# A change to a kernel

A Trainium2 kernel in raw Bass. Each change is traced through the code before it is run; then its result is given, and at the end why.

## The inputs

From the reference program:

~~~python
kernel_name = 'mk_perceiver_d1_seqx_r4_2d76fa'
~~~

The reference program's inputs, by name, type and shape:

~~~text
x: float32 [64, 32, 256]
ctx_1024: float32 [64, 257, 256]
L0_xattn_w_q: float32 [256, 1024]
L0_xattn_w_k: float32 [256, 1024]
L0_xattn_w_v: float32 [256, 1024]
L0_xattn_w_o: float32 [1024, 256]
L0_attn_Wq: float32 [256, 256]
L0_attn_Wk: float32 [256, 256]
L0_attn_Wv: float32 [256, 256]
L0_attn_Wo: float32 [256, 256]
L0_attn_bo: float32 [256]
L0_ffn_w_gate: float32 [704, 256]
L0_ffn_w_up: float32 [704, 256]
L0_ffn_w_down: float32 [256, 704]
~~~

## The kernel

This version passes the check below. Parts that the changes do not touch are left out, as marked.

~~~python
from collections import namedtuple
from contextlib import ExitStack, contextmanager
import concourse.bass as bass
from concourse import mybir
P = 128
ALU = mybir.AluOpType
ACT = mybir.ActivationFunctionType
F32 = mybir.dt.float32
U32 = mybir.dt.uint32
BF16 = mybir.dt.bfloat16
AX_X = mybir.AxisListType.X
LN_EPS = 1e-5
# ... lines 13 to 21 left out
class Chain:
    def __init__(self, eng, sem, per_tile):
        self.eng, self.sem, self.per_tile = eng, sem, per_tile
    def begin(self, tile):
# ... lines 26 to 38 left out
def perceiver_layer(nc, x, ctx_1024, xw_q, xw_k, xw_v, xw_o, sw_q, sw_k, sw_v, sw_o, sb_o,
                    w_gate, w_up, w_down, out):
    B, SQ, D = x.shape
    SK = ctx_1024.shape[1]
    XI = xw_q.shape[1]
    F = w_gate.shape[0]
# ... lines 45 to 47 left out
    T = N // P
    BT = P // SQ
    KD = D // P
    XP = XI // P
    FC = -(-F // P)
# ... lines 53 to 62 left out
    with ExitStack() as ctx:
# ... lines 64 to 67 left out
        banks = ctx.enter_context(nc.psum_tensor("bank", [P, 8, 512], F32))
        bank = [banks[:, i, :] for i in range(4)]
# ... lines 70 to 73 left out
        ident = sb("ident", [P, P])
# ... lines 75 to 89 left out
        xall = sb("xall", [P, T, D])
# ... lines 91 to 98 left out
        n_xn = sb("n_xn", [P, D])
        n_xnT = sb("n_xnT", [P, KD, P])
# ... lines 101 to 121 left out
        f_out, f_out_late = sb("f_out", [P, D]), sb("f_out_late", [P, D])
# ... lines 123 to 139 left out
        for at, dst in ((w_gate_at, wgT), (w_up_at, wuT)):
# ... lines 141 to 145 left out
        for c0 in range(0, FC, 2):
# ... lines 147 to 166 left out
        def statistics(part, step):
# ... lines 168 to 171 left out
            nc.vector.tensor_scalar(n_ve[:, t0:t1], n_mv[:, t0:t1, 1], LN_EPS, None, ALU.add).then_inc(s_n_ve, 1)
# ... lines 173 to 193 left out
        def turn_over(n, out):
            for _ in range(n):
                nc.tensor.matmul(out, ident[:], ident[:], start=True, stop=True)
        def cross_attention():
            with ExitStack() as st1:
# ... lines 199 to 242 left out
                s_s, s_sh, s_e, s_p = sem("scores"), sem("shifted"), sem("exp_ready"), sem("probsT_ready")
                s_o, s_oc = sem("out_ready"), sem("oT_ready")
# ... lines 245 to 257 left out
                def sp_program(sp):
                    def load_rows(part):
                        t0, t1 = PARTS[part]
                        sp.dma_start(xall[:, t0:t1, :], x_dram[:, t0:t1, :]).then_inc(s_x[part], 16)
# ... lines 262 to 288 left out
                    for at, w in ((w_gate_at, w_gate), (w_up_at, w_up)):
                        dst = w_raw[:, at:at + FC * D].rearrange("p (c d) -> p c d", c=FC)
                        sp.dma_start(dst[:, 0:FC - 1, :],
                                     w[0:(FC - 1) * P, :].rearrange("(c p) d -> p c d", p=P)).then_inc(s_w, 16)
                        sp.dma_start(dst[0:FR, FC - 1, :], w[(FC - 1) * P:F, :]).then_inc(s_w, 16)
# ... lines 294 to 309 left out
                def pool_program(pool, rest):
# ... lines 311 to 322 left out
                    def blanks():
# ... lines 324 to 331 left out
                        nc.gpsimd.memset(wdT[:, FC - 1, :], 0.0).then_inc(s_clear, 1)
# ... lines 333 to 369 left out
                def pe_program(pe, rest):
                    def turn(t):
                        pe.wait_ge(s_xn, t + 1)
                        for k in range(KD):
                            last = nc.tensor.transpose(bank[1][:, k * P:(k + 1) * P], xn[:, k * P:(k + 1) * P],
                                                       ident[:])
                        if isinstance(t, int) and t < NAT:
                            pe.wait_ge(s_c0[0 if t == 0 else 1], 16 * BT)
                            for k in range(KD):
                                last = nc.tensor.transpose(bank[1][:, (KD + k) * P:(KD + k + 1) * P],
                                                           c_first[:, t, k * P:(k + 1) * P], ident[:])
                        last.then_inc(s_t, 1)
                    def project_q(t):
                        if not (isinstance(t, int) and t == 0):
                            pe.wait_ge(s_x1, t)
                        for j in range(XP):
                            for k in range(KD):
                                last = nc.tensor.matmul(bank67[:, j // 4, (j % 4) * P:(j % 4 + 1) * P],
                                                        xwq[:, k, j * P:(j + 1) * P], xcT[:, k, :],
                                                        start=(k == 0), stop=(k == KD - 1))
                        last.then_inc(s_q, 1)
                    def project_k(t):
                        pe.wait_ge(s_tc, t + 1)
                        for j in range(XP):
                            for k in range(KD):
                                last = nc.tensor.matmul(bank[2 + j // 4][:, (j % 4) * P:(j % 4 + 1) * P],
                                                        xwk[:, k, j * P:(j + 1) * P], xcT[:, KD + k, :],
                                                        start=(k == 0), stop=(k == KD - 1))
                        last.then_inc(s_k, 1)
                    def scores(t):
                        pe.wait_ge(s_qc, t + 1)
                        pe.wait_ge(s_kc, t + 1)
                        pe.wait_ge(s_kca, t + 1)
                        for j in range(XP):
                            for b in range(BT):
                                last = nc.tensor.matmul(bank[0][b * SQ:(b + 1) * SQ, j * 2 * SQ:(j + 1) * 2 * SQ],
                                                        qT[:, j, b * SQ:(b + 1) * SQ],
                                                        kb[:, j, b].rearrange("p h k -> p (h k)"),
                                                        start=True, stop=True, tile_position=(0, b * SQ))
                        last.then_inc(s_s, 1)
                    def project_v(t, last_o):
                        if last_o is not None:
                            pe.wait_ge(s_oc, last_o)
                        for half in range(2):
                            for k in range(KD):
                                last = nc.tensor.matmul(bank45[:, half, :], xcT[:, KD + k, :],
                                                        xwv[:, k, half * 512:(half + 1) * 512],
                                                        start=(k == 0), stop=(k == KD - 1))
                        last.then_inc(s_v, 1)
                    def weigh(t, spread):
                        pe.wait_ge(s_p, t + 1)
                        pe.wait_ge(s_vc, t + 1)
                        if spread is not None:
                            pe.wait_ge(s_kc, spread + 1)
                            pe.wait_ge(s_kca, spread + 1)
                        for h in range(H):
                            j, half = h // 2, (h % 2) * XD
                            for b in range(BT):
                                rows = slice(b * SQ, (b + 1) * SQ)
                                last = nc.tensor.matmul(bank2345[half:half + XD, b, j * SQ:(j + 1) * SQ],
                                                        v[rows, h * XD:(h + 1) * XD], pT[rows, h, :],
                                                        start=True, stop=True, tile_position=(b * SQ, half))
                        last.then_inc(s_o, 1)
                    def output(t):
                        pe.wait_ge(s_oc, t + 1)
                        for j in range(XP):
                            last = nc.tensor.matmul(bank67[:, 0, 0:D], oT[:, j].rearrange("p b q -> p (b q)"),
                                                    xwo[:, j, :], start=(j == 0), stop=(j == XP - 1))
                        last.then_inc(s_y, 1)
# ... lines 439 to 443 left out
                    project_k(0)
                    pe.wait_ge(s_qw, 16)
                    project_q(0)
                    pe.wait_ge(s_const_ready, 1)
                    pe.wait_ge(s_wabs, 2)
                    for j in range(XP):
                        last = nc.tensor.matmul(bank[1][:, j:j + 1], wk_abs[:, 0, j * P:(j + 1) * P], ones[:, 0:1],
                                                start=True, stop=True)
                    last.then_inc(s_col, 1)
                    scores(0)
                    pe.wait_ge(s_vw, 16)
                    project_v(0, None)
# ... lines 456 to 471 stand in the diff
                            parts, rows, width, dst = groups[n]
                            if n >= len(wt_bank):
                                pe.wait_ge(s_wtc, n + 1 - len(wt_bank))
                            for src, m, r, col in parts:
# ... lines 476 to 498 stand in the diff
                    pe.wait_ge(s_reach, 1)
# ... lines 500 to 502 left out
                    output(T - 1)
                    rest.turn_o(0)
                    rest.project_v(1, None)
                    rest.scores(1)
                    pe.wait_ge(s_tops, 1)
                    for i in range(2):
                        last = nc.tensor.transpose(bank45[0:1, 1, i * P:(i + 1) * P], tops[:, i:i + 1], ident[:])
                    last.then_inc(s_topsall, 1)
                    rest.output(0)
# ... lines 512 to 521 left out
                def act_program(act, rest):
                    def turned(src):
                        return src.rearrange("p (k n) -> p k n", n=P)
                    def copy_xc(t):
                        act.wait_ge(s_t, t + 1)
                        if isinstance(t, int) and t < NAT:
                            nc.scalar.copy(xcT[:], turned(bank[1][:])).then_inc(s_tc, 1)
                        else:
                            nc.scalar.copy(xcT[:, 0:KD, :], turned(bank[1][:, 0:D])).then_inc(s_tc, 1)
                    def copy_q(t):
                        act.wait_ge(s_q, t + 1)
                        act.wait_ge(s_qu, t + 1)
                        nc.scalar.copy(qT[:].rearrange("p (a j) n -> p a (j n)", a=2), bank67[:]).then_inc(s_qc, 1)
                    def exp(t):
                        act.wait_ge(s_sh, t + 1)
                        nc.scalar.activation(pr[:], pr[:], ACT.Exp).then_inc(s_e, 1)
                    def copy_v(t):
                        act.wait_ge(s_v, t + 1)
                        nc.scalar.copy(v[:].rearrange("p (a n) -> p a n", a=2), bank45[:]).then_inc(s_vc, 1)
                    def copy_o(t):
                        act.wait_ge(s_o, t + 1)
                        nc.scalar.copy(oT[:].rearrange("p j b q -> p b j q"),
                                       bank2345[:, :, 0:XP * SQ].rearrange("p b (j q) -> p b j q", q=SQ))\
                            .then_inc(s_oc, 1)
# ... lines 546 to 570 left out
                    for part, (t0, t1) in enumerate(KPARTS):
                        with act.Fori(t0 - 2, t1 - 2) as t:
                            spread_k(t + 1)
                            copy_q(t + 1)
                            copy_o(t)
                            exp(t + 1)
                            copy_v(t + 1)
                            copy_keys(t + 2, part + 1)
                            copy_xc(t + 2)
                    def copy_weights(n0, n1):
                        for n in range(n0, n1):
                            parts, rows, width, dst = groups[n]
                            act.wait_ge(s_wt, n + 1)
# ... lines 584 to 601 stand in the diff
                    rest.normalise_n(2)
                    copy_weights(0, 3)
                    rest.exp(1)
                    copy_weights(3, 6)
                    rest.copy_xn(2)
                    rest.grid_x(0)
                    rest.copy_qk(2)
                    copy_weights(6, len(groups))
                    rest.copy_v(2)
                    rest.copy_oT(1)
                def dve_program(dve, rest):
                    def tile_of(buf, t):
                        return buf[:, bass.ds(t, 1), :].rearrange("p o d -> p (o d)")
# ... lines 615 to 624 left out
                    def softmax_shift(t):
# ... lines 626 to 631 left out
                        nc.vector.tensor_tensor(pr[:], pr[:], pm[:].unsqueeze(2).to_broadcast([P, H, SQ]),
                                                ALU.subtract).then_inc(s_sh, 1)
# ... lines 634 to 639 left out
                    def watch_context(t):
                        dve.wait_ge(s_sl, 16 * t + 16)
                        slab_step.begin(t)
                        nc.vector.tensor_reduce(c_red[:], slab[:], AX_X, ALU.max,
                                                apply_absolute_value=True).then_inc(s_slu, 1)
                        dve.wait_ge(s_slu, t + 1)
                        slab_step(nc.vector.tensor_tensor(tops[:, 0:1], tops[:, 0:1], c_red[:], ALU.max))
                        slab_step.end()
# ... lines 648 to 655 left out
                    def add_residual(t):
                        dve.wait_ge(s_y, t + 1)
                        nc.vector.tensor_tensor(tile_of(xall, t), bank67[:, 0, 0:D], tile_of(xall, t),
                                                ALU.add).then_inc(s_x1, 1)
                    def take_stats(t):
                        dve.wait_ge(s_x1, t + 2)
                        nc.vector.bn_stats(n_stats[:, bass.ds(t, 1), :].rearrange("p o e -> p (o e)"), tile_of(xall, t))\
                            .then_inc(s_n_st, 1)
# ... lines 664 to 681 left out
                    def tile_step(t, residual, context, rows, spread, slice_):
# ... lines 683 to 722 left out
                    nc.vector.tensor_copy(reach[:], bank[1][:, 0:XP]).then_inc(s_colc, 1)
# ... lines 724 to 751 left out
                    take_stats(T - 3)
                    spread_k(T - 1)
                    step.end()
                    watch_context(T - 2)
                    step.begin(T - 1)
# ... lines 757 to 760 left out
                    step.end()
                    fin = Chain(dve, s_fin, 5)
# ... lines 763 to 774 stand in the diff
                    dve.sem_inc(s_tops, 1)
                    add_residual(T - 1)
                    take_stats(T - 1)
# ... lines 778 to 792 left out
        def all_keys():
            with ExitStack() as st1:
# ... lines 795 to 816 left out
                sc = psb("scores", [P, 2, SK])
# ... lines 818 to 837 left out
                s_oc = sem("g_oT_ready")
# ... lines 839 to 848 left out
                def sp_program(sp):
                    sp.dma_start(xall[:], x_dram).then_inc(s_xl, 16)
# ... lines 851 to 868 left out
                def pe_program(pe):
# ... lines 870 to 879 left out
                    with pe.Fori(0, B) as b:
# ... lines 881 to 913 left out
                        def scores(g):
                            for r in range(HG):
                                h = g * HG + r
                                last = nc.tensor.matmul(bank[1 + g % 2][r * SQ:(r + 1) * SQ, 0:SK], qz[:, h, :],
                                                        kT[:, h // 2, :], start=True, stop=True,
                                                        tile_position=(0, r * SQ))
                            last.then_inc(s_s, 1)
# ... lines 921 to 941 left out
                        pe.wait_ge(s_oc, b + 1)
# ... lines 943 to 947 left out
                def act_program(act):
# ... lines 949 to 955 left out
                    with act.Fori(0, B) as b:
                        act.wait_ge(s_ct, b + 2)
                        nc.scalar.copy(ctxT[:], keys[:, :, 0:SK]).then_inc(s_cc, 1)
                        for n in range(NKV):
                            act.wait_ge(s_kv, b * NKV + n + 1)
                            if n < XP:
                                nc.scalar.copy(kT[:, n, :], bank45[:, n % 2, 0:SK]).then_inc(s_kvc, 1)
# ... lines 963 to 978 left out
                        nc.scalar.copy(oT[:], bank67[:, 0, 0:XP * SQ].rearrange("p (j q) -> p j q", j=XP))\
                            .then_inc(s_oc, 1)
                        act.wait_ge(s_y, b + 1)
                        act.wait_ge(s_yd, 16 * b + 16)
                        nc.scalar.copy(y[:], bank67[0:SQ, 1, 0:D]).then_inc(s_yc, 1)
                    act.wait_ge(s_n_shift, 3)
                def dve_program(dve):
# ... lines 986 to 994 left out
                    nc.vector.tensor_scalar(ve[:], mv[:, :, 1], LN_EPS, None, ALU.add).then_inc(s_ve, 1)
# ... lines 996 to 1005 left out
                    with dve.Fori(0, B) as b:
                        step.begin(b)
                        dve.wait_ge(s_q, b + 1)
                        for half in range(2):
                            rows = slice(half * XD, (half + 1) * XD)
                            nc.vector.tensor_copy(
                                qz[rows, :, :].rearrange("p (j o) q -> p o j q", o=2)[:, half],
                                bank[0][rows, 0:XP * SQ].rearrange("p (j q) -> p j q", j=XP)).then_inc(s_qc, 1)
# ... lines 1014 to 1027 left out
                    nc.vector.tensor_tensor(xall[:].rearrange("p t d -> p (t d)"),
                                            xall[:].rearrange("p t d -> p (t d)"),
                                            xnT[:].rearrange("p k n -> p (k n)"), ALU.add).then_inc(s_x1, 1)
                    dve.wait_ge(s_x1, 1)
                    for t in range(T):
                        last = nc.vector.bn_stats(n_stats[:, t, :], xall[:, t, :])
# ... lines 1034 to 1036 left out
                    n_step.begin(2)
                    statistics(2, n_step)
                    shifts(dve, 2)
# ... lines 1040 to 1048 stand in the diff
            s_n_xn = sem("n_xn_ready")
            s_n_xt, s_n_xc = sem("n_xn_turned"), sem("n_xnT_ready")
# ... lines 1051 to 1065 left out
            s_f_d, s_f_out, s_stored = sem("f_down"), sem("f_out_ready"), sem("out_stored")
            s_late, s_l_f = sem("late_f_dve_steps"), sem("last_f_dve_steps")
            s_l_hg, s_l_hq = sem("last_h_grid_begun"), sem("last_hq_begun")
            s_l_ht, s_l_hc = sem("last_hq_turned"), sem("last_hqT_ready")
            s_l_d, s_l_out, s_l_stored = sem("last_down"), sem("last_out_ready"), sem("last_out_stored")
# ... lines 1071 to 1082 left out
            down_bank, late_down_bank = bank45[:, 1, 2 * P:2 * P + D], bank[3][:, 0:D]
            def sp_parts(sp, at):
                def steps():
                    sp.sem_inc(s_stored, 16)
                    with sp.Fori(at, at + T - 2) as t:
                        sp.wait_ge(s_f_out, t + 2)
                        sp.dma_start(out_dram[:, bass.ds(t - at, 1), :].rearrange("p o d -> p (o d)"),
                                     f_out[:]).then_inc(s_stored, 16)
                    if at == 0:
                        mark(sp)
                    sp.wait_ge(s_f_out, at + T)
                    sp.dma_start(out_dram[:, T - 2, :], f_out_late[:]).then_inc(s_stored, 16)
                def last():
                    sp.wait_ge(s_l_out, 1)
                    sp.dma_start(out_dram[:, T - 1, :], f_out[:]).then_inc(s_l_stored, 16)
                    sp.wait_ge(s_stored, 16 * T)
                    sp.wait_ge(s_l_stored, 16)
                def settle():
                    sp.wait_ge(s_f_hq, at + T)
                    sp.wait_ge(s_f_out, at + T)
                    sp.wait_ge(s_stored, 16 * (at + T))
                return SpParts(steps, last, settle)
            def pool_parts(pool, at):
# ... lines 1106 to 1116 left out
                def residual(t):
                    pool.wait_ge(s_x2, t + 1)
                    nc.gpsimd.tensor_tensor(a_res[:], xall[:, bass.ds(t - at, 1), :].rearrange("p o d -> p (o d)"),
                                            bo_rows[:], ALU.add).then_inc(s_a_res, 1)
# ... lines 1121 to 1134 left out
            def pe_parts(pe, at):
                def scores(t, first=2):
                    score_bank = score_banks(first)
                    for g in range(RG):
                        if g == 1:
                            pe.wait_ge(s_a_kb, t + 1)
                            pe.wait_ge(s_a_qc, t + 1)
                        nc.tensor.matmul(score_bank[:, g, :], causal_rows[:].rearrange("p b q -> p (b q)"),
                                         key_copies[:, 0:GH, :].rearrange("p h k -> p (h k)"),
                                         start=True, stop=False)
                    for j in range(KD):
                        for b in range(BT):
                            for g in range(RG):
                                rows = slice(g * RR, (g + 1) * RR)
                                last = nc.tensor.matmul(
                                    score_bank[b * SQ:(b + 1) * SQ, g, j * RH * SQ:(j + 1) * RH * SQ],
                                    a_qT[rows, j, b * SQ:(b + 1) * SQ],
                                    a_kb[rows, j, b].rearrange("p h k -> p (h k)"),
                                    start=False, stop=(j == KD - 1), tile_position=(g * RR, b * SQ))
                    last.then_inc(s_a_s, 1)
                def turn_h(t, shifted, turned):
                    if shifted is not None:
                        pe.wait_ge(s_a_sh, shifted)
                    if turned is not None:
                        pe.wait_ge(s_n_xc, turned)
                    pe.wait_ge(s_f_hq, t + 1)
                    turn_hidden(s_f_ht)
                def turn_hidden(done, c0=0, c1=FC):
                    for c in range(c0, c1):
                        m = P if c < FC - 1 else FR
# ... lines 1165 to 1178 stand in the diff
                    pe.wait_ge(s_f_hc, t + 1)
                    pe.wait_ge(s_f_out, t + 1)
# ... lines 1181 to 1195 stand in the diff
                        pe.wait_ge(s_a_vc, t + 3)
                    pe.wait_ge(s_f_xq, t + 1)
                    for k in range(KD):
                        last = nc.tensor.transpose(into[:, k * P:(k + 1) * P], f_xq[:, k * P:(k + 1) * P], ident[:])
                    last.then_inc(s_f_xt, 1)
                def multiply_x(w, dst, done):
                    for k in range(KD):
                        for c0, c1 in ((0, 512), (512, F)):
                            last = nc.tensor.matmul(dst[:, c0 // 512, 0:c1 - c0], f_xqT[:, k, :],
                                                    w[:, k, c0:c1], start=(k == 0), stop=(k == KD - 1))
                    last.then_inc(done, 1)
                def gate(t, added):
# ... lines 1208 to 1212 left out
                    if added is not None:
                        pe.wait_ge(s_f_out, added)
# ... lines 1215 to 1217 left out
                def values(t):
# ... lines 1219 to 1229 left out
                def project_qk(t, shifted):
                    pe.wait_ge(s_n_xc, t + 1)
                    if shifted is not None:
                        pe.wait_ge(s_a_sh, shifted)
# ... lines 1234 to 1238 left out
                def project_v(t, hidden):
                    if hidden is not None:
                        pe.wait_ge(s_f_h, hidden)
                    for k in range(KD):
                        last = nc.tensor.matmul(bank67[:, 1, D:2 * D], n_xnT[:, k, :], swv[:, k, :],
                                                start=(k == 0), stop=(k == KD - 1))
                    last.then_inc(s_a_v, 1)
                def turn_o(t):
# ... lines 1247 to 1251 left out
                def output(t):
                    pe.wait_ge(s_a_otc, t + 1)
                    for k in range(KD):
                        last = nc.tensor.matmul(bank[1][:, 0:D], a_oT[:, k, :], swo[:, k, :],
                                                start=(k == 0), stop=(k == KD - 1))
                    last.then_inc(s_a_y, 1)
                def step(t, attend, norm, gated, down):
# ... lines 1259 to 1271 left out
                    if attend:
                        values(t)
                    if down:
                        down_product(t - 3, t - 1)
                    project_v(t + 1, t - 1 if gated else None)
                    if attend:
                        turn_o(t)
                def drain():
                    t = at + T - 1
                    scores(t)
                    turn_xq(t - 2)
                    output(t - 1)
                    gate(t - 2, t - 2)
                    turn_h(t - 3, t + 1, None)
# ... lines 1286 to 1292 stand in the diff
                    late_down(t - 3)
                    gate(t - 1, None)
# ... lines 1295 to 1300 stand in the diff
                    if at == 0:
# ... lines 1302 to 1321 stand in the diff
                    pe.sem_inc(s_f_ht, 1)
                    pe.sem_inc(s_f_d, 1)
                def settle():
# ... lines 1325 to 1331 stand in the diff
                        return 3
                    return 1 if isinstance(t, int) and t < 3 else 2
                def turned(src, n):
                    return src.rearrange("p (k n) -> p k n", n=P)[:, 0:n, :]
                def copy_h(t):
                    act.wait_ge(s_f_ht, t + 1)
                    copy_late_chunks()
                    nc.scalar.copy(f_hqT[:, 0:4, :], turned(h_bank[0][:, :], 4)).then_inc(s_f_hc, 1)
                def copy_late_chunks():
                    nc.scalar.copy(f_hqT[:, 4:FC - 1, :], turned(h_bank[1], FC - 5))
                    return nc.scalar.copy(f_hqT[0:FR, FC - 1, :], h_bank[1][0:FR, (FC - 5) * P:(FC - 4) * P])
                def normalise_n(t):
                    act.wait_ge(s_n_shift, shifts_for(t))
                    if not (isinstance(t, int) and t == at):
                        act.wait_ge(s_n_xt, t)
# ... lines 1347 to 1355 stand in the diff
                def copy_xq(t, source=bank67[:, 1, :]):
                    act.wait_ge(s_f_xt, t + 1)
                    nc.scalar.copy(f_xqT[:], turned(source, KD)).then_inc(s_f_xc, 1)
# ... lines 1359 to 1365 left out
                def grid_x(t):
                    grid(f_xn[:], f_grid_x[:], s_f_xs, s_f_xg, t)
                def copy_qk(t):
                    act.wait_ge(s_a_qk, t + 1)
                    nc.scalar.mul(a_qT[:], turned(bank[3][:, :], KD), D ** -0.5).then_inc(s_a_qc, 1)
# ... lines 1371 to 1375 left out
                def copy_v(t):
                    act.wait_ge(s_a_v, t + 1)
                    nc.scalar.copy(a_v[:, :, 0:SD], bank67[:, 1, D:2 * D].rearrange("p (h d) -> p h d", h=H))\
                        .then_inc(s_a_vc, 1)
                def copy_oT(t):
                    act.wait_ge(s_a_ot, t + 1)
                    nc.scalar.copy(a_oT[:], turned(bank[0][:, :], KD)).then_inc(s_a_otc, 1)
                def grid_h(t):
                    grid(f_hn, f_grid[:], s_f_hs, s_f_hg, t)
                def step(t, attend, norm, gated, down):
# ... lines 1386 to 1388 left out
                    copy_xn(t + 1)
                    if attend:
                        exp(t)
                    if gated:
                        tanh(t - 2)
                    if norm:
                        grid_x(t - 1)
                    if down:
                        copy_h(t - 3)
                    copy_qk(t + 1)
                    if gated:
                        grid_h(t - 2)
# ... lines 1401 to 1406 stand in the diff
                    exp(t)
                    tanh(t - 2)
                    copy_h(t - 3)
# ... lines 1410 to 1427 stand in the diff
                def last():
                    act.wait_ge(s_l_ht, 1)
# ... lines 1430 to 1438 stand in the diff
                f_step = Chain(dve, s_f, F_STEPS)
                late_step = Chain(dve, s_late, F_STEPS)
                last_step = Chain(dve, s_l_f, F_STEPS + 2)
                def tile_of(t):
                    return xall[:, bass.ds(t - at, 1), :].rearrange("p o d -> p (o d)")
                def blocks(a):
                    return a.rearrange("p (n e) -> p n e", e=QBLK)
                def add_out(t):
# ... lines 1447 to 1455 stand in the diff
                def take_max(t, first=2):
                    a_step.begin(t)
                    dve.wait_ge(s_a_s, t + 1)
                    a_step.later(nc.vector.tensor_reduce(a_top, a_scores(first), AX_X, ALU.max))
                def subtract_max(first=2):
# ... lines 1461 to 1464 left out
                def turn_exp(t):
                    dve.wait_ge(s_a_e, t + 1)
                    nc.vector.transpose(a_sT[:], a_s[:]).then_inc(s_a_st, 1)
                def divide(t):
# ... lines 1469 to 1480 left out
                def row_moments():
# ... lines 1482 to 1486 left out
                    nc.vector.tensor_scalar(f_ve[:], f_mv[:, 1:2], LN_EPS, None, ALU.add).then_inc(s_f_ve, 1)
# ... lines 1488 to 1573 left out
                def drain():
# ... lines 1575 to 1579 left out
                    subtract_max()
                    row_moments()
                    turn_exp(t)
# ... lines 1583 to 1586 left out
                    divide(t)
                    f_step.begin(t - 2)
                    gate_h(f_step, t - 2)
                    raise_h(f_step, t - 2)
                    take_top_h(f_step)
                    add_attention(t)
# ... lines 1593 to 1600 stand in the diff
                    to_grid(nc, f_step, f_hn, f_grid[:])
                    x_rounded()
# ... lines 1603 to 1614 left out
                    if at == 0:
                        mark(dve)
# ... lines 1617 to 1647 stand in the diff
        rest_sp, rest_pool, rest_pe, rest_act, rest_dve = layer()
        with nc.Block() as block:
            @block.sync
            def _(sp):
# ... lines 1652 to 1654 left out
                with failed(sp):
                    rest.settle()
                    keys_sp(sp)
                    again = rest_sp(sp, T)
                    again.steps()
                    again.settle()
# ... lines 1661 to 1670 left out
            def _(pe):
# ... lines 1672 to 1674 left out
                with failed(pe):
                    keys_pe(pe)
                    again = rest_pe(pe, T)
                    again.recount()
                    again.steps(-1)
                    again.settle()
                rest.last()
            @block.scalar
            def _(act):
# ... lines 1684 to 1686 left out
                with failed(act):
                    keys_act(act)
# ... lines 1689 to 1694 stand in the diff
                rest = rest_dve(dve, 0)
                rest.begin()
                cross_dve(dve, rest)
                rest.steps(1)
                with failed(dve):
                    keys_dve(dve)
# ... lines 1701 to 1708 stand in the diff
    step(nc.vector.reciprocal(inv, scale))
def scale_blocks(nc, step, w, xn, amax, scale, inv, nb):
# ... lines 1711 to 1765 left out
~~~

## The check

Each version is built for the chip and then run in the instruction-level simulator with its race detector on. The run must end, and the outputs must be finite and agree with the reference within bounds. A version can fail by a data race, a semaphore race, a deadlock, NaN or inf, wrong values, a read of memory that it has not written, or a refusal by the build. The simulator fills memory that was never written with NaN and refuses most reads of bytes that still belong to an earlier tile.

## Change 1, to the kernel above

~~~diff
--- before.py
+++ after.py
@@ -456,16 +456,19 @@
                     pe.wait_ge(s_colc, 1)
                     turn(1)
                     pe.wait_ge(s_ow, 16)
-                    def tile_step(t):
+                    def attend(t):
                         project_k(t + 1)
                         project_q(t + 1)
                         weigh(t, t + 1)
                         scores(t + 1)
-                        project_v(t + 1, t + 1)
-                        turn(t + 2)
-                        output(t)
-                    tile_step(0)
-                    with pe.Fori(1, T - 2) as t:
+                    def tile_step(t):
+                        project_v(t, t)
+                        turn(t + 1)
+                        output(t - 1)
+                        attend(t)
+                    attend(0)
+                    tile_step(1)
+                    with pe.Fori(2, T - 1) as t:
                         tile_step(t)
                     def turn_weights(n0, n1):
                         for n in range(n0, n1):
@@ -476,23 +479,16 @@
                                 last = nc.tensor.transpose(wt_bank[n % len(wt_bank)][0:m, col:col + r],
                                                            w_raw[0:r, src:src + m], ident[0:r, 0:r])
                             last.then_inc(s_wt, 1)
-                    project_k(T - 1)
-                    pe.wait_ge(s_sh, T - 1)
-                    rest.turn_xn(0)
-                    project_q(T - 1)
-                    weigh(T - 2, T - 1)
-                    rest.wait_xnT(0)
-                    scores(T - 1)
+                    rest.turn_xn(0, None, 1)
+                    project_v(T - 1, T - 1)
                     pe.wait_ge(s_load, 16 * 5)
-                    pe.wait_ge(s_oc, T - 1)
                     rest.project_qk(0, None)
-                    project_v(T - 1, T - 1)
-                    rest.project_v(0, None)
+                    output(T - 2)
                     pe.wait_ge(s_sh, T)
                     rest.scores(0, 0)
-                    output(T - 2)
+                    weigh(T - 1, None)
+                    rest.project_v(0, None)
                     rest.turn_xn(1, 1)
-                    weigh(T - 1, None)
                     rest.values(0)
                     pe.wait_ge(s_oc, T)
                     rest.project_qk(1, None)
@@ -584,18 +580,18 @@
                             nc.scalar.copy(dst, wt_bank[n % len(wt_bank)][0:rows, 0:width]).then_inc(s_wtc, 1)
                     spread_k(T - 1)
                     rest.normalise_n(0)
-                    rest.copy_xn(0)
                     copy_q(T - 1)
                     copy_o(T - 2)
+                    rest.copy_xn(0, 1)
                     exp(T - 1)
+                    copy_v(T - 1)
                     rest.copy_qk(0)
-                    copy_v(T - 1)
+                    rest.normalise_n(1)
                     act.wait_ge(s_clear, 3)
+                    rest.exp(0)
                     rest.copy_v(0)
-                    rest.normalise_n(1)
-                    rest.exp(0)
+                    copy_o(T - 1)
                     rest.copy_xn(1)
-                    copy_o(T - 1)
                     rest.copy_qk(1)
                     rest.copy_oT(0)
                     rest.copy_v(1)
@@ -763,12 +759,12 @@
                     fin.begin(0)
                     fin(nc.vector.tensor_tensor(reach[:], reach[:], q_top[:], ALU.mult))
                     dve.sem_inc(s_reach, 1)
+                    watch_context(T - 1)
+                    add_residual(T - 2)
+                    take_stats(T - 2)
                     rest.take_max(0, 0)
                     rest.subtract_max(0)
-                    watch_context(T - 1)
                     rest.turn_exp(0)
-                    add_residual(T - 2)
-                    take_stats(T - 2)
                     rest.divide(0)
                     dve.wait_ge(s_hb, 1)
                     fin(nc.vector.tensor_reduce(tops[0:XP, 1:2], bank45[0:XP, 0, 0:2], AX_X, ALU.max))
@@ -1040,9 +1036,9 @@
                 return sp_program, pool_program, pe_program, act_program, dve_program
         SpParts = namedtuple("SpParts", "steps last settle")
         PoolParts = namedtuple("PoolParts", "residual steps")
-        PeParts = namedtuple("PeParts", "scores turn_xn wait_xnT project_qk values project_v turn_o output steps last recount settle")
-        ActParts = namedtuple("ActParts", "normalise_n copy_xn copy_qk copy_v exp grid_x copy_oT steps last recount")
-        DveParts = namedtuple("DveParts", "begin take_max subtract_max turn_exp divide steps last settle")
+        PeParts = namedtuple("PeParts", "scores turn_xn project_qk values project_v turn_o output steps last recount settle")
+        ActParts = namedtuple("ActParts", "normalise_n copy_xn copy_qk copy_v exp grid_x copy_oT steps last recount settle")
+        DveParts = namedtuple("DveParts", "begin take_max subtract_max turn_exp divide steps")
         def layer():
             s_a = sem("a_dve_steps")
             s_fx, s_f = sem("x_dve_steps"), sem("f_dve_steps")
@@ -1165,14 +1161,12 @@
                         last = nc.tensor.transpose(h_bank[c // 4][0:m, (c % 4) * P:(c % 4 + 1) * P],
                                                    f_hq[:, c * P:c * P + m], ident[:])
                     last.then_inc(done, 1)
-                def wait_xnT(t):
-                    pe.wait_ge(s_n_xc, t + 1)
-                def turn_xn(t, shifted=None):
+                def turn_xn(t, shifted=None, to=0):
                     if shifted is not None:
                         pe.wait_ge(s_a_sh, shifted)
                     pe.wait_ge(s_n_xn, t + 1)
                     for k in range(KD):
-                        last = nc.tensor.transpose(bank[0][:, k * P:(k + 1) * P], n_xn[:, k * P:(k + 1) * P],
+                        last = nc.tensor.transpose(bank[to][:, k * P:(k + 1) * P], n_xn[:, k * P:(k + 1) * P],
                                                    ident[:])
                     last.then_inc(s_n_xt, 1)
                 def down_product(t, gated):
@@ -1181,15 +1175,18 @@
                     if gated is not None:
                         pe.wait_ge(s_f_h, gated)
                     multiply_down(down_bank).then_inc(s_f_d, 1)
-                def multiply_down(into, c0=0, c1=FC):
+                def multiply_down(into, c0=0, c1=FC, opens=True):
                     for c in range(c0, c1):
                         last = nc.tensor.matmul(into, f_hqT[:, c, :], wdT[:, c, :],
-                                                start=(c == 0), stop=(c == FC - 1))
+                                                start=(opens and c == 0), stop=(c == FC - 1))
                     return last
+                def open_late_down(t):
+                    pe.wait_ge(s_f_out, t + 1)
+                    nc.tensor.matmul(late_down_bank, ident[:], xall[:, t - at, :], start=True, stop=False)
                 def late_down(t):
+                    open_late_down(t)
                     pe.wait_ge(s_f_hc, t + 1)
-                    pe.wait_ge(s_f_out, t + 1)
-                    multiply_down(late_down_bank).then_inc(s_f_d, 1)
+                    multiply_down(late_down_bank, 0, FC, False).then_inc(s_f_d, 1)
                 def turn_xq(t, into=None):
                     if into is None:
                         into = bank67[:, 1, :]
@@ -1286,7 +1283,9 @@
                     values(t)
                     up()
                     pe.wait_ge(s_f_hc, t - 2)
+                    turn_over(3, late_down_bank[:, 0:P])
                     turn_o(t)
+                    turn_over(3, late_down_bank[:, 0:P])
                     output(t)
                     pe.wait_ge(s_f_h, t - 1)
                     turn_xq(t - 1, bank67[:, 1, :])
@@ -1295,6 +1294,7 @@
                     up()
                     pe.wait_ge(s_x2, t + 2)
                     turn_xq(t, bank[1])
+                    turn_over(9, bank[1][:, 2 * P:3 * P])
                     gate(t, None)
                     turn_h(t - 2, None, None)
                     up()
@@ -1302,20 +1302,20 @@
                         mark(pe)
                     late_down(t - 2)
                     turn_h(t - 1, None, None)
-                    turn_over(6, bank[1][:, 0:P])
                     late_down(t - 1)
-                    turn_over(10, bank[1][:, 0:P])
+                    turn_over(7, bank[1][:, 0:P])
                 def steps(first):
                     run_steps(pe, step, first, at)
                     drain()
                 def last():
                     pe.wait_ge(s_l_hq, 1)
                     turn_hidden(s_l_ht, 0, 4)
+                    open_late_down(T - 1)
+                    pe.wait_ge(s_l_hc, 1)
+                    multiply_down(late_down_bank, 0, 2, False)
                     pe.wait_ge(s_f_hq, T)
                     turn_hidden(s_l_ht, 4, FC)
-                    pe.wait_ge(s_l_hc, 1)
-                    pe.wait_ge(s_f_out, T)
-                    multiply_down(late_down_bank, 0, 4)
+                    multiply_down(late_down_bank, 2, 4)
                     pe.wait_ge(s_l_hc, 2)
                     multiply_down(late_down_bank, 4, FC).then_inc(s_l_d, 1)
                 def recount():
@@ -1325,7 +1325,7 @@
                     pe.wait_ge(s_l_hq, at // T + 1)
                     pe.wait_ge(s_f_hq, at + T)
                     pe.wait_ge(s_f_out, at + T)
-                return PeParts(scores, turn_xn, wait_xnT, project_qk, values, project_v, turn_o, output, steps, last, recount, settle)
+                return PeParts(scores, turn_xn, project_qk, values, project_v, turn_o, output, steps, last, recount, settle)
             def act_parts(act, at):
                 def shifts_for(t):
                     if at:
@@ -1347,9 +1347,9 @@
                     nc.scalar.activation(n_xn[:], xall[:, bass.ds(t - at, 1), :].rearrange("p o d -> p (o d)"),
                                          ACT.Identity, bias=n_shift[:, bass.ds(t - at, 1)],
                                          scale=n_rstd[:, bass.ds(t - at, 1)]).then_inc(s_n_xn, 1)
-                def copy_xn(t):
+                def copy_xn(t, at_bank=0):
                     act.wait_ge(s_n_xt, t + 1)
-                    nc.scalar.copy(n_xnT[:], turned(bank[0][:, :], KD)).then_inc(s_n_xc, 1)
+                    nc.scalar.copy(n_xnT[:], turned(bank[at_bank][:, :], KD)).then_inc(s_n_xc, 1)
                 def exp(t):
                     act.wait_ge(s_a_sh, t + 1)
                     nc.scalar.activation(a_s[:], a_s[:], ACT.Exp).then_inc(s_a_e, 1)
@@ -1401,6 +1401,9 @@
                     copy_v(t + 1)
                     if attend:
                         copy_oT(t)
+                def copy_out(t, into):
+                    act.wait_ge(s_f_d, t + 1)
+                    nc.scalar.copy(into, late_down_bank).then_inc(s_f_out, 1)
                 def drain():
                     t = at + T - 1
                     copy_xq(t - 2)
@@ -1410,18 +1413,23 @@
                     grid_x(t - 1)
                     copy_oT(t)
                     copy_xq(t - 1)
+                    act.wait_ge(s_stored, 16 * (t - 3) + 16)
+                    copy_out(t - 3, f_out[:])
                     grid_x(t)
                     grid_h(t - 2)
                     tanh(t - 1)
                     copy_xq(t, bank[1])
                     tanh(t)
+                    grid_h(t - 1)
                     copy_h(t - 2)
-                    grid_h(t - 1)
                     if at == 0:
                         mark(act)
                     copy_h(t - 1)
+                    act.wait_ge(s_stored, 16 * (t - 2) + 16)
+                    copy_out(t - 2, f_out[:])
                     grid(f_hn[:, 0:FA], f_grid[:, 0:FA], s_f_hs, s_l_hg, t)
                     grid(f_hn[:, FA:], f_grid[:, FA:], s_f_hs, s_f_hg, t)
+                    copy_out(t - 1, f_out_late[:])
                 def steps(first):
                     run_steps(act, step, first, at)
                     drain()
@@ -1430,9 +1438,14 @@
                     nc.scalar.copy(f_hqT[:, 0:4, :], turned(h_bank[0][:, :], 4)).then_inc(s_l_hc, 1)
                     act.wait_ge(s_l_ht, 2)
                     copy_late_chunks().then_inc(s_l_hc, 1)
+                    act.wait_ge(s_l_d, 1)
+                    act.wait_ge(s_stored, 16 * T)
+                    nc.scalar.copy(f_out[:], late_down_bank).then_inc(s_l_out, 1)
+                def settle():
+                    act.wait_ge(s_stored, 16 * (at + T))
                 def recount():
                     act.sem_inc(s_f_hc, 1)
-                return ActParts(normalise_n, copy_xn, copy_qk, copy_v, exp, grid_x, copy_oT, steps, last, recount)
+                return ActParts(normalise_n, copy_xn, copy_qk, copy_v, exp, grid_x, copy_oT, steps, last, recount, settle)
             def dve_parts(dve, at):
                 a_step = Chain(dve, s_a, A_STEPS)
                 x_step = Chain(dve, s_fx, X_STEPS)
@@ -1447,9 +1460,6 @@
                     dve.wait_ge(s_f_d, t + 1)
                     dve.wait_ge(s_stored, 16 * t + 16)
                     nc.vector.tensor_tensor(f_out[:], down_bank, tile_of(t), ALU.add).then_inc(s_f_out, 1)
-                def add_late_out(t, into):
-                    dve.wait_ge(s_f_d, t + 1)
-                    nc.vector.tensor_tensor(into, late_down_bank, tile_of(t), ALU.add).then_inc(s_f_out, 1)
                 def a_scores(first):
                     return score_banks(first).rearrange("p g (n k) -> p g n k", k=SQ)
                 a_top = a_m[:].rearrange("p (g n) -> p g n", g=RG)
@@ -1593,8 +1603,6 @@
                     row_moments()
                     scale_h(f_step)
                     scale_x(t, False)
-                    dve.wait_ge(s_stored, 16 * (t - 3) + 16)
-                    add_late_out(t - 3, f_out[:])
                     x_to_grid(t)
                     x_from_grid()
                     dve.wait_ge(s_f_hg, t - 1)
@@ -1617,31 +1625,22 @@
                     raise_h(last_step, t)
                     take_top_h(last_step)
                     scale_h(last_step)
-                    dve.wait_ge(s_stored, 16 * (t - 2) + 16)
-                    add_late_out(t - 2, f_out[:])
                     dve.wait_ge(s_l_hg, at // T + 1)
                     dve.wait_ge(s_f_ht, t)
                     round_last(last_step, 0, FA, s_l_hq)
-                    add_late_out(t - 1, f_out_late[:])
                     dve.wait_ge(s_f_hg, t + 1)
                     round_last(last_step, FA, F, s_f_hq)
                     last_step.end()
                 def steps(first):
                     run_steps(dve, step, first, at)
                     drain()
-                def last():
-                    dve.wait_ge(s_l_d, 1)
-                    dve.wait_ge(s_stored, 16 * T)
-                    nc.vector.tensor_tensor(f_out[:], late_down_bank, xall[:, T - 1, :], ALU.add).then_inc(s_l_out, 1)
                 def begin():
                     dve.sem_inc(s_f_out, 1)
                     if at == 0:
                         dve.sem_inc(s_x2, 1)
                     else:
                         dve.sem_inc(s_f, 2 * F_STEPS)
-                def settle():
-                    dve.wait_ge(s_stored, 16 * (at + T))
-                return DveParts(begin, take_max, subtract_max, turn_exp, divide, steps, last, settle)
+                return DveParts(begin, take_max, subtract_max, turn_exp, divide, steps)
             return sp_parts, pool_parts, pe_parts, act_parts, dve_parts
         cross_sp, cross_pool, cross_pe, cross_act, cross_dve = cross_attention()
         keys_sp, keys_pool, keys_pe, keys_act, keys_dve = all_keys()
@@ -1689,6 +1688,7 @@
                     again = rest_act(act, T)
                     again.recount()
                     again.steps(-1)
+                    again.settle()
                 rest.last()
             @block.vector
             def _(dve):
@@ -1701,8 +1701,6 @@
                     again = rest_dve(dve, T)
                     again.begin()
                     again.steps(-1)
-                    again.settle()
-                rest.last()
 def block_scales(nc, step, w, amax, scale, inv):
     step(nc.vector.tensor_reduce(amax, w, AX_X, ALU.max, apply_absolute_value=True))
     step(nc.vector.tensor_scalar(scale, amax, 1.0 / 6.0, 1e-12, ALU.mult, ALU.max))
~~~

### Trace

1. The diff, hunk by hunk.
 - PE loop: `tile_step` is rotated into `attend` plus `tile_step`. Banks 0 to 7, `s_oc`.
 - PE hand-over: `rest.turn_xn(0, None, 1)` goes to bank 1. `output(T - 2)` and `weigh(T - 1, None)` move. The waits `s_sh >= T-1`, `wait_xnT(0)` and one `s_oc >= T-1` go.
 - ACT hand-over: `copy_xn(0, 1)` comes after `copy_o(T - 2)`; `copy_v`, `exp(0)`, `normalise_n(1)` and `copy_o(T-1)` move.
 - DVE hand-over: `watch_context(T-1)`, `add_residual(T-2)` and `take_stats(T-2)` come before `take_max(0, 0)`.
 - Namedtuples: `wait_xnT` and DVE `last`/`settle` go; ACT gains `settle`.
 - `turn_xn` gains `to`; `multiply_down` gains `opens`; `open_late_down` is new (bank 3, `ident`, `xall`).
 - PE drain: `turn_over(3, ...)` twice on bank 3, and `turn_over(9, bank[1][:, 2 * P:3 * P])`. The tail fillers change, and `last` is split.
 - ACT: `copy_xn` takes a bank, `copy_out` replaces DVE `add_late_out`, and `last`/`settle` gain the output copy and waits.
 - DVE: the late adds, `last` and `settle` are removed. The Block calls follow.

2. Does the rotated loop issue the same work? The old order was k1, q1, weigh0, scores1, v1, turn2, output0. The new one is `attend(0)` = k1, q1, weigh0, scores1, then `tile_step(1)` = v1, turn2, output0, and k2, q2, weigh1, scores2. For t=2 it gives v2, turn3, output1, k3 and so on. The last trip, t=T-2, gives v(T-2), turn(T-1), output(T-3), k(T-1), q(T-1), weigh(T-2), scores(T-1). The sequence is identical, and `turn(2)` still gets an int.

3. Is bank 1 free for `turn_xn(0, None, 1)`? Its last content is `turn(T-1)`, read by `copy_xc(T-1)`. `project_k(T-1)` waited `s_tc >= T`, so that read is over. `s_n_xn >= 1` covers `n_xn`. The removed `s_sh` wait guarded bank 0, which is no longer written here. `scores(T-1)` overwrites bank 0 after `weigh(T-2)` waited `s_p >= T-1`, which follows softmax T-2.

4. Banks 2 to 5 at the hand-over. `project_v(T-1, T-1)` waits `s_oc >= T-1`, so `copy_o(T-2)` has read them; `project_qk(0)` into bank 3 follows that wait. `weigh(T-1)` then writes bank 3, after `rest.scores(0, 0)` waited `s_a_kb >= 1` and `s_a_qc >= 1`, and banks 4 and 5 after `s_vc >= T`. `output(T-2)` takes bank 6 after `s_qc >= T` from `scores(T-1)`. `oT` is rewritten by `copy_o(T-1)` only after `s_o >= T`, later on PE than `output(T-2)`.

5. Can the hand-over deadlock?
 - ACT `copy_xn(0)` needs `turn_xn(0)`, which needs `copy_q(T-1)`, issued earlier on ACT.
 - `exp(T-1)` and `copy_v(T-1)` need scores and v of T-1, both issued by then.
 - DVE `add_residual(T-2)` needs `output(T-2)`, which is before `rest.scores(0, 0)`.
 - ACT `exp(0)` needs `subtract_max(0)`, which needs those scores, which need `copy_qk(0)`, before `exp(0)` on ACT.
 - `copy_v(0)` needs `weigh(T-1)` past, whose `s_p` comes from work before the DVE hunk.
 - `copy_xn(1)` needs `normalise_n(1)`, now earlier.
 No cycle appears in the printed lines. The producers of `s_a_kb` and `s_p` are left out.

6. Residual through the PE. `open_late_down` does ident.T @ xall tile with `start=True`, and later products use `start=False`. In `last`, chunks 0-1 use `opens=False`; chunks 2-3 have c above 0, so `start` is false; chunks 4 to FC-1 close. The Trainium skill states that the first matmul clears the bank's bits and the rest accumulate, so the sum is x plus down. For tile T-1, `pe.wait_ge(s_x2, t + 2)` in drain orders the xall write. The operands are SBUF, and the output is 256 columns of one bank.

7. `s_f_out` counts: `begin` gives 1, and tile n brings it to n+2. `late_down(t-2)` waits `s_f_out >= t-1`, meaning tile t-3 is copied out. ACT's `copy_out(t-3)` precedes it, fed by `late_down(t-3)` earlier on PE. `copy_out(t-2)` waits `16*(t-2)+16` stored, which SP supplies after its preset 16. `open_late_down(T-1)` waits `s_f_out >= T`, met by `copy_out(T-2)`. ACT `last` waits `s_l_d`, then `s_stored >= 16*T`, before rewriting `f_out`. These close.

8. First new fillers: `turn_over(3, late_down_bank[:, 0:P])` writes bank 3. Its last readers are DVE's reads of `scores(t)`; `turn_h(t - 3, t + 1, None)` waited `s_a_sh >= t+1`. Might `values(t)` sit in bank 3, still unread by `divide`? Its bank is left out, but `values(0)` is issued right after `weigh(T-1)` and before `pe.wait_ge(s_oc, T)`, while `copy_o` reads banks 2 to 5. That placement points away from bank 3.

9. Third filler. The printed order on PE is `pe.wait_ge(s_x2, t + 2)`, `turn_xq(t, bank[1])`, `turn_over(9, bank[1][:, 2 * P:3 * P])`, `gate(t, None)`. `turn_xq` transposes into bank[1][:, 0:256], and its last transpose does `.then_inc(s_f_xt, 1)`. `turn_over` contains only matmuls, with no wait. On ACT, `copy_xq(t, bank[1])` waits `s_f_xt >= t+1` and reads `turned(source, KD)`, which is bank[1][:, 0:256]. The increment releases that read exactly as PE goes on to nine writes of bank 1, columns 256 to 383, on all 128 partitions.

10. Does any line order the nine writes against the read? The copy's `s_f_xc` can only be waited for by what follows, and `turn_over` waits on nothing. ACT's wait is met before the first filler, so it does not follow the fillers either. The bytes are disjoint. The Trainium skill's PSUM page says two engines on one bank and quadrant at once collide, disjoint columns included, and that the guard must be by bank. All four quadrants are shared here.

11. Does the surrounding code treat the bank as the unit? `down_bank` is bank 5 columns 256:512, and `down_product` waits `s_f_h`. `project_v` takes bank 7 columns 256:512, and its `hidden` argument waits `s_f_h`. `turn_xq`, writing bank 7 columns 0:256, has an `s_a_vc` wait. These waits fit bank-level ordering between disjoint columns. The new filler has none.

12. Would timing keep them apart? Before `copy_xq(t)` ACT has `tanh(t-1)`, which depends on `gate(t-1)`; PE issues `up()` and a wait between that gate and the transposes. ACT may well stand ready at `s_f_xt`, so overlap is likely, and in any case no ordering exists.

13. Tail fillers: `turn_over(7, bank[1][:, 0:P])` comes after `gate(t)`, which consumes the copied xq, so the bank 1 read is past. ACT `settle` replaces the DVE one with the same count.

14. Weighing. The hand-over, the counts and the accumulation close on printed lines. The one open place is `turn_over(9, bank[1][:, 2 * P:3 * P])` beside `copy_xq(t, bank[1])`: an unordered PE write and ACT read of one PSUM bank, present on every schedule. The forecast is a data race by bank conflict. The remaining doubt is whether disjoint columns are held against it.

Verdict before the run: it fails with a data race (chance of passing: 33 in 100).

### Result

The version failed with a data race.

~~~text
PsumBankConflict: PSUM bank conflict (core 0): Activation READ(bank) and the earlier PE WRITE(bank) both use PSUM bank 1, partitions 0-31, and nothing orders them: the earlier instruction is PE instruction #4231 and engine Activation is only synchronized with PE instructions through #4222.
Prior Instruction I-1811 :  PE Matmult out=[dt.float32@bank_set+768:[[4096, 128], [1, 128]]] in=[dt.float32@ident_set:[[128, 128], [1, 128]], dt.float32@ident_set:[[128, 128], [1, 128]]] start_tensor_calc=True stop_tensor_calc=True tile_size=(128, 128) tile_position=(0, 0) 
Current Instruction I-3253 : ACT TensorCopy wait:S[f_xq_turned]>=16 out=[dt.float32@f_xqT_set:[[256, 128], [1, 256]]] in=[dt.float32@bank_set+512:[[4096, 128], [1, 256]]]  update:S[f_xqT_ready]++1
~~~

## Trying a fix

Steps 9 and 10 found it: PE #4231 is the ninth filler (offset 768, bank 1), I-3253 is `copy_xq(t, bank[1])` at offset 512, synchronized through #4222, the last transpose before the fillers. The fillers can precede the increment, behind the existing `s_x2` wait that likely frees bank 1.

~~~diff
--- before.py
+++ after.py
@@ -1294,6 +1294,6 @@
                     up()
                     pe.wait_ge(s_x2, t + 2)
+                    turn_over(9, bank[1][:, 2 * P:3 * P])
                     turn_xq(t, bank[1])
-                    turn_over(9, bank[1][:, 2 * P:3 * P])
                     gate(t, None)
                     turn_h(t - 2, None, None)
~~~

The nine products now come before the transposes on PE, so the `s_f_xt` increment that releases `copy_xq` follows them, and no write of bank 1 remains between it and `gate(t, None)`. No count changes. The new risk is an earlier reader of bank 1 that only the `s_f_xq` wait inside `turn_xq` orders; the `s_x2` wait likely covers `output(t)`. A fault in the later copies or in `last` could still have been hidden. Chance of passing: 77 in 100.

The patched version passed the check.

The run confirms that with the nine fillers ahead of `turn_xq(t, bank[1])` no bank conflict is reported and the outputs agree; the patched version was not run on a chip. The patch cures the fault. It keeps all nine products but gives up running them while ACT copies, and it puts them before the transposes. That the `s_x2` wait frees bank 1 was guessed from left-out lines. A filler in another free bank is another place to mend.

## Why change 1 failed

The message reports that nothing orders the two accesses of bank 1. The rule that decides the case stands on the Trainium skill's PSUM page: a TensorE write and a ScalarE read of one bank and quadrant at once collide even at disjoint columns, raise an error and mostly return wrong data.

Before the change PE went from `turn_xq(t, bank[1])` to `gate(t, None)` with no write of bank 1 between. What `gate` waits for first is left out, but that version passed the check.

On a chip. Nothing keeps the two apart, so a chip run is at risk (not run).

The trace in hindsight. The forecast was right, by the real cause. Steps 9 and 10 decided it, and both hold.

The result settles the doubt of step 14: disjoint columns are held against the pair. Step 8 placed `values` away from bank 3 by inference from its place in the order, since its bank is left out. It is wrong that `values(0)` comes right after `weigh(T-1)`: in the new order `rest.project_v(0, None)` and `rest.turn_xn(1, 1)` stand between them. It does still come before the wait `s_oc >= T`. Step 5 relied on unseen producers of `s_a_kb` and `s_p`. Step 12 guessed at timing, and no run shows it. The patched version keeps the hand-over, the counts and the bank 3 fillers, so the checker accepts those together; no run tested any of them alone. The trace named no second fault, and the run of the patched version showed none.

To carry over. When filler matmuls are added after a PE instruction whose increment releases another engine's read, check that they target a different PSUM bank from that read, or different quadrants of the bank, or that a wait stands between; disjoint columns of the same bank and quadrants do not separate them.
